# A change to a kernel

A Trainium2 kernel in raw Bass for eight cores. Each change is traced through the code before it is run; then its result is given, and at the end why.

## The inputs

From the reference program:

~~~python
kernel_name = 'mk_audio_tower_d1_tok_audfeat512_r4_d1e34b'
~~~

The reference program's inputs, by name, type and shape, before any split over the cores:

~~~text
x: float32 [32, 256, 23]
L0_tok_W: float32 [128, 115]
L0_tok_b: float32 [128]
L0_tok_gamma: float32 [128]
L0_tok_beta: float32 [128]
L0_attn_W_dq: float32 [128, 64]
L0_attn_W_uq: float32 [64, 128]
L0_attn_W_qr: float32 [64, 16]
L0_attn_W_dkv: float32 [128, 85]
L0_attn_W_ukv: float32 [85, 256]
L0_attn_W_kr: float32 [128, 16]
L0_attn_W_o: float32 [128, 128]
L0_attn_q_ln_g: float32 [64]
L0_attn_q_ln_b: float32 [64]
L0_attn_kv_ln_g: float32 [85]
L0_attn_kv_ln_b: float32 [85]
L0_ffn_gw1: float32 [128, 64]
L0_ffn_gb1: float32 [64]
L0_ffn_gw2: float32 [64, 8]
L0_ffn_gb2: float32 [8]
L0_ffn_we1: float32 [8, 128, 256]
L0_ffn_be1: float32 [8, 256]
L0_ffn_we2: float32 [8, 256, 128]
L0_ffn_be2: float32 [8, 128]
~~~

## The kernel

This version passes the check below. Parts that the changes do not touch are left out, as marked.

~~~python
from contextlib import ExitStack
import numpy as np
import concourse.bass as bass
from concourse import mybir
F32 = mybir.dt.float32
F32R = mybir.dt.float32r
BF16 = mybir.dt.bfloat16
ALU = mybir.AluOpType
ACT = mybir.ActivationFunctionType
AX = mybir.AxisListType
CORES = 8
B_ALL, T_IN, D_IN = 32, 256, 23
B = B_ALL // CORES
CTX = 5
T = T_IN - (CTX - 1)
TILE = T // 2
K_IN = CTX * D_IN
K_PAD = 120
D = 128
N_TOK = B * T
CH = 2 * T
N_CH = N_TOK // CH
CONV_CH = B_ALL * T // CH
CT = CH // TILE
HEADS, DH, R = 8, 16, 2
DQ = DH + R
Q_PROJ, KV_PROJ = D // 2, 2 * D // 3
ROT = HEADS * R
EXPERTS, HID = 8, 256
EPS = 1e-5
SCALE = float(1.0 / np.sqrt(np.float32(DQ)))
STACK = 3 * DQ
SLOT = 64
PROJ_W = 3 * D + 4 * ROT
STAT_W = D + Q_PROJ + KV_PROJ + 1
FRAME_PARTS = (1, 1, 2, 3, 3, 3, 3)
RING = 3
FOLD = 10
W_PIECES = 8
UNITS = N_CH * EXPERTS
ACTS = 8
WIDE = 256
GROUPS = ((0, 1), (1, B))
WARM = (8, 5, 8, 3, 8, 11, 6, 8, 8, 4)
BUSY = {"slots": 1, "stack": 0, "maxima": 2, "masked": 0, "values": 1, "row": 3}
PREPARED = 10
PACK = (("wdq", D, Q_PROJ), ("wdkv", D, KV_PROJ + 1), ("wkr", D, 2 * ROT), ("wo_t", D, D), ("eye", 128, 128),
        ("centre", D, D), ("wq_raw", Q_PROJ, D + 2 * ROT), ("wk_raw", KV_PROJ, 2 * D), ("q_gb", Q_PROJ, 2),
        ("kv_gb", KV_PROJ, 2))
FFN_PACK = (("be1", D, 2 * EXPERTS), ("be2", D, EXPERTS), ("gw1", D, 64), ("gb1", 64, 1), ("gw2", 65, EXPERTS))
TOKEN_PACK = (("trig", TILE, 2 * 4 * ROT), ("rank", TILE, EXPERTS))
R_EXP, R_DIFF, R_END = 2, 13, 24
def width(pack):
    return sum(cols for _, _, cols in pack)
# ... lines 55 to 63 left out
def build(nc, A, out):
    ctx = ExitStack()
    with ctx:
        def sb(name, shape, dt=F32, where=ctx):
            return where.enter_context(nc.sbuf_tensor(name, shape, dt))
        def sem(name):
            return ctx.enter_context(nc.semaphore(name))
# ... lines 71 to 155 left out
        W, F, K = columns(pack, PACK), columns(ffn_pack, FFN_PACK), columns(token_pack, TOKEN_PACK)
# ... lines 157 to 163 left out
        ps = ctx.enter_context(nc.psum_tensor("ps", [128, 8, 512], F32))
        def bank(k, rows, cols, at=0):
            return ps[0:rows, k, at:at + cols]
        def spread_bank(n):
            return BC + (n % 2 if n > EXPERTS else 0)
        TR = 0
        Y = (0, 4, 0, 0)
        S, P, M0, M1 = 2, 4, 6, 7
        G = (0, 1)
        BC, UP = 0, 2
        def score_bank(b, k):
            return TR if (b, k) == (B - 1, 1) else S
        def score_t_bank(b, k):
            return {(B - 2, 1): TR, (B - 1, 0): S, (B - 1, 2): S}.get((b, k), P)
        DOWN = (6, 7)
        OUT = ((M0, 0), (M0, 0), (M1, 256), (M1, 256))
# ... lines 180 to 195 left out
        def relu_out(c):
            return relu_own[:, c * CH:c * CH + CH] if c < N_CH else relu_other[c % RING][:, :]
        def group_tiles(g):
            return slice(2 * GROUPS[g][0], 2 * GROUPS[g][1])
        def group(x, g):
            return x[:, GROUPS[g][0] * T:GROUPS[g][1] * T]
        def chunk(x, c):
            return x[:, c * CH:c * CH + CH]
# ... lines 204 to 233 left out
        def _(pool):
# ... lines 235 to 267 left out
                step(pool.tensor_scalar(wq_g[:, :], wq_raw, q_gb[:, 0:1], None, ALU.mult))
                step(pool.tensor_scalar(wk_g[:, :], wk_raw, kv_gb[:, 0:1], None, ALU.mult))
                assert done == PREPARED
            prepare()
            def split_weights(k):
                if k == 0:
                    pool.wait_ge(s_raw1, 16)
                n = EXPERTS * HID // W_PIECES
                cols = slice(k * n, k * n + n)
                pool.tensor_copy(w1_hi[:, cols], w1_raw[:, cols]).then_inc(s_wsplit, 1)
                pool.wait_ge(s_wsplit, 2 * k + 1)
                pool.tensor_tensor(w1_lo[:, cols], w1_raw[:, cols], w1_hi[:, cols].bitcast(F32), ALU.subtract)\
                    .then_inc(s_wsplit, 1)
            def rotate(b):
                q = b % 2
                pool.wait_ge(s_scaled, 2 * b + 2)
                ra = rope[q][:, :, :, :, :].rearrange("p t s a r -> p (t s a r)")
                pool.tensor_tensor(ra, ra, trig, ALU.mult).then_inc(s_pool, 1)
                pool.wait_ge(s_pool, b + 1)
                rr = rope[q][:, :, :, :, :].rearrange("p t s a (h r) -> p (t s) a h r", r=R)
                pool.tensor_tensor(x_tok[q][:, :, :, :, DH:].rearrange("p t s h r -> p (t s) h r"),
                                   rr[:, :, 0], rr[:, :, 1], ALU.add).then_inc(s_rope, 1)
            def causal(b, parts):
                p = b % 2
                for k in parts:
                    units, t = ((2, p1[p][:, :, :, :]), (4, p0[p][:, 0:2, :, 0:TILE]), (6, p0[p][:, 2:4, :, 0:TILE]))[k]
                    wait(pool, s_masked, 3 * b + k)
                    pool.wait_ge(s_exp, 6 * b + units)
                    pool.tensor_tensor(held[:, 0:1], held[:, 1:2], held[:, 1:2], ALU.mult)
                    v = t.rearrange("p a b q -> p (a b) q")
                    pool.affine_select(out=v, in_=v, compare_op=ALU.is_ge, fill=0.0, base=0,
                                       pattern=[[0, v.shape[1]], [1, TILE]], channel_multiplier=-1)\
                        .then_inc(s_masked, 1)
            def gate_power(c):
                pool.wait_ge(s_var2, c + 1)
                pool.tensor_tensor(st2[:, 1, :], st2[:, 3, :], half4[:, :], ALU.pow).then_inc(s_pow, 1)
            for k in range(2):
                split_weights(k)
            pool.wait_ge(s_bn, CONV_CH + 2)
            pool.tensor_scalar(group(h, 1), group(relu_own, 1), vecs[:, 8:9], vecs[:, 9:10], ALU.mult, ALU.add)\
                .then_inc(s_normed1, 1)
            pool.wait_ge(s_normed1, 1)
            pool.wait_ge(s_hs_hi, 2)
            pool.tensor_tensor(group(hs_lo, 1), group(h, 1), group(hs_hi, 1).bitcast(F32), ALU.subtract)\
                .then_inc(s_hs_lo1, 1)
            split_weights(2)
            pool.wait_ge(s_token, 16)
            rotate(0)
            for k in range(3, 6):
                split_weights(k)
            rotate(1)
            for k in range(6, W_PIECES):
                split_weights(k)
            pool.wait_ge(s_ffn_in, 16)
            pool.tensor_copy(gw1_hi[:, :], gw1).then_inc(s_gsplit, 1)
            pool.wait_ge(s_gsplit, 1)
            pool.tensor_tensor(gw1_lo[:, :], gw1, gw1_hi[:, :].bitcast(F32), ALU.subtract).then_inc(s_gsplit, 1)
            pool.memset(be2_two[:, 2 * EXPERTS:], 0.0)
            pool.tensor_copy(be2_two[:, 0:2 * EXPERTS].rearrange("p (a e) -> p a e", a=2),
                             be2.rearrange("p (a e) -> p a e", a=1).to_broadcast([D, 2, EXPERTS])).then_inc(s_be2, 1)
            for i in range(1, B):
                if i + 1 < B:
                    rotate(i + 1)
                if i >= 2:
                    causal(i - 2, (2,))
                causal(i - 1, (0, 1))
            causal(B - 2, (2,))
            causal(B - 1, (0, 1))
            gate_power(0)
            causal(B - 1, (2,))
            gate_power(1)
        @block.scalar
        def _(act):
            act.dma_start(conv_in[:, :], A["conv_in"]).then_inc(s_conv_in, 16)
            act.dma_start(pack[:, :], A["pack"]).then_inc(s_pack, 16)
            act.wait_ge(s_cell, 2)
            act.activation(warm[:, 0:1], cell[0:TILE, 1:2], ACT.Sqrt)
            act.wait_ge(s_conv_in, 16)
            for c in range(CONV_CH):
                act.wait_ge(s_conv, c + 1)
                if c >= N_CH + RING:
                    act.wait_ge(s_bn, c - RING + 1)
                act.activation(relu_out(c), bank(c % 4, D, CH), ACT.Relu, bias=conv_bias).then_inc(s_relu, 1)
                if c == 4:
                    act.wait_ge(s_pack, 16)
                    act.wait_ge(s_pool_c, 1)
                    act.activation(bq_wide[:, :], ones[0:Q_PROJ, :], ACT.Identity, scale=q_gb[:, 1:2])\
                        .then_inc(s_wide, 1)
                    act.activation(bkv_wide[:, :], ones[0:KV_PROJ, :], ACT.Identity, scale=kv_gb[:, 1:2])\
                        .then_inc(s_wide, 1)
            act.wait_ge(s_fold, 2)
            act.activation(stat_hi[:, :], bank(4, D, STAT_W), ACT.Identity).then_inc(s_fold_hi, 1)
            act.wait_ge(s_fold, 3)
            act.activation(proj_hi[:, :], bank(5, D, PROJ_W), ACT.Identity).then_inc(s_fold_hi, 1)
            act.wait_ge(s_bn, CONV_CH + 1)
            act.activation(vecs[:, 10:11], vecs[:, 3:4], ACT.Sqrt).then_inc(s_root, 1)
            act.wait_ge(s_bn, CONV_CH + 2)
            for g in range(len(GROUPS)):
                act.activation(group(hs_hi, g), group(relu_own, g), ACT.Identity, scale=vecs[:, 8:9],
                               bias=vecs[:, 9:10]).then_inc(s_hs_hi, 1)
            def square(g):
                act.wait_ge(s_stat, g + 1)
                tiles = group_tiles(g)
                act.activation(squares[:, tiles, :], ps[0:TILE, tiles, 0:STAT_W], ACT.Square).then_inc(s_square, 1)
            def token_root(g):
                act.wait_ge(s_varis, g + 1)
                tiles = group_tiles(g)
                act.activation(sums[:, :, tiles], varis[:, :, tiles], ACT.Sqrt).then_inc(s_root, 1)
            def slots_high(b):
                x, sl = x_tok[b % 2], slots[b % 2]
                act.wait_ge(s_rope, b + 1)
                act.wait_ge(s_x, 4 * (b + 1))
                wait(act, s_tr, 4 * (b - 1))
                if b == 0:
                    act.wait_ge(s_pool_c, 3 + 4 + B)
                act.activation(sl[:, :, :, :, 0:DQ].rearrange("p t s h d -> p (t s h) d"),
                               x[:, :, :, :, :].rearrange("p t s h d -> p (t s h) d"), ACT.Identity)\
                    .then_inc(s_slot_hi, 1)
                for side in range(2):
                    at = DQ * (1 + side)
                    act.activation(sl[:, :, side, :, at:at + DQ], x[:, :, side, :, :], ACT.Identity)\
                        .then_inc(s_slot_hi, 1)
            def move_stack(b, k):
                act.wait_ge(s_tr, 4 * b + 2 * k + 1)
                wait(act, s_st, 6 * (b - 2))
                act.activation(stack[b % 3][:, 1 - k, :, 0:TILE],
                               bank(TR, 2 * SLOT, 4 * TILE).rearrange("p (a b) -> p a b", a=4), ACT.Identity)\
                    .then_inc(s_tr_act, 1)
            def max_out(b):
                act.wait_ge(s_mt, b + 1)
                wait(act, s_m_dma[b % 2], 32 * (b // 2))
                act.activation(neg_max_t[b % 2][:, :], bank(S, HEADS, T), ACT.Identity).then_inc(s_mt_out, 1)
            def exp(b, u):
                half, k = u % 2, u // 2
                act.wait_ge(s_st, 6 * b + u + 1)
                if u == 0:
                    wait(act, s_pv, b - 1)
                dst = p1[b % 2][:, :, half, :] if k == 0 else p0[b % 2][:, 2 * k - 2:2 * k, half, :]
                src = bank(score_t_bank(b, k) + half, TILE, 4 * TILE if k == 0 else 2 * WIDE)\
                    .rearrange("p (a b) -> p a b", a=4 if k == 0 else 2)[:, :, 0:TILE if k == 0 else T]
                act.activation(dst, src, ACT.Exp, scale=SCALE).then_inc(s_exp, 1)
            def values_out(b):
                act.wait_ge(s_pv, b + 1)
                wait(act, s_ot, b)
                act.activation(o_sb[:, :, :], bank(M0, D, 2 * T).rearrange("p (a b) -> p a b", a=2), ACT.Identity)\
                    .then_inc(s_o_out, 1)
            def feat_out(b):
                act.wait_ge(s_nt, b + 1)
                wait(act, s_wo, b)
                act.activation(o_feat[:, :], bank(M1, D, T), ACT.Identity).then_inc(s_nt_out, 1)
            def gate_square(c):
                act.wait_ge(s_cen, c + 1)
                act.activation(sq2[:, :, :], bank(G[c], TILE, 4 * D).rearrange("p (a b) -> p a b", a=4), ACT.Square,
                               scale=float(D ** -0.5)).then_inc(s_sq2, 1)
            def gate_high(c):
                act.wait_ge(s_xt, c + 1)
                act.activation(chunk(xh, c), bank(G[c], D, CH), ACT.Identity).then_inc(s_xh, 1)
            def gate_relu(c):
                act.wait_ge(s_gate, c + 1)
                wait(act, s_logit, c)
                act.activation(gh[0:64, :], bank(G[c], 64, CH), ACT.Relu, bias=gb1).then_inc(s_gh, 1)
            def router_exp(c):
                act.wait_ge(s_router, R_END * c + R_EXP)
                act.activation(rt[0][:, :, :], rt[1][:, :, :], ACT.Exp).then_inc(s_rexp, 1)
            def router_tanh(c):
                act.wait_ge(s_router, R_END * c + R_DIFF)
                act.activation(rs[:, 4, :], rs[:, 3, :], ACT.Tanh, scale=0.5).then_inc(s_rexp, 1)
            def combine_out(c):
                act.wait_ge(s_ct, c + 1)
                act.activation(comb_t[c][:, :], bank(G[c], D, CH), ACT.Identity).then_inc(s_ct_out, 1)
            square(0)
            token_root(0)
            slots_high(0)
            square(1)
            move_stack(0, 0)
            move_stack(0, 1)
            token_root(1)
            act.activation(warm[:, 1:2], cell[0:TILE, 0:1], ACT.Exp)
            act.wait_ge(s_pick, 16)
            act.wait_ge(s_blank, 1)
            for i in range(B - 1):
                slots_high(i + 1)
                if i >= 2:
                    values_out(i - 2)
                if i == 0:
                    act.activation(pick[0:2 * EXPERTS, :, :], pick_raw[:, :, :], ACT.Identity).then_inc(s_picked, 1)
                move_stack(i + 1, 0)
                if i >= 1:
                    exp(i - 1, 0)
                    exp(i - 1, 1)
                move_stack(i + 1, 1)
                if i >= 1:
                    exp(i - 1, 2)
                if i >= 2:
                    feat_out(i - 2)
                if i >= 1:
                    exp(i - 1, 3)
                max_out(i)
                if i >= 1:
                    exp(i - 1, 4)
                    exp(i - 1, 5)
            z = B - 1
            values_out(z - 2)
            exp(z - 1, 0)
            exp(z - 1, 1)
            exp(z - 1, 2)
            exp(z - 1, 3)
            max_out(z)
            exp(z - 1, 4)
            exp(z - 1, 5)
            feat_out(z - 2)
            exp(z, 0)
            exp(z, 1)
            exp(z, 2)
            exp(z, 3)
            gate_square(0)
            exp(z, 4)
            exp(z, 5)
            gate_high(0)
            values_out(z - 1)
            gate_relu(0)
            feat_out(z - 1)
            router_exp(0)
            act.activation(warm[:, 0:1], cell[0:TILE, 0:1], ACT.Gelu)
            def gelu(n):
                e, p = n % EXPERTS, n % ACTS
                wait(act, s_down, n - ACTS + 1)
                for half in range(2):
                    act.wait_ge(s_up, 2 * n + half + 1)
                    act.activation(act_f[p][:, half, :], bank(UP + 2 * (n % 2) + half, D, CH), ACT.Gelu,
                                   bias=be1[:, 2 * e + half:2 * e + half + 1]).then_inc(s_gelu, 1)
            gelu(0)
            router_tanh(0)
            gelu(1)
            values_out(z)
            gelu(2)
            combine_out(0)
            gelu(3)
            feat_out(z)
            gelu(4)
            gelu(5)
            gate_square(1)
            gelu(6)
            gate_high(1)
            gelu(7)
            gate_relu(1)
            router_exp(1)
            for n in range(8, UNITS):
                gelu(n)
                if n == 9:
                    router_tanh(1)
                if n == 11:
                    combine_out(1)
        @block.vector
        def _(dve):
            V = nc.vector
            count = {}
            def link(ins, s=s_prep):
                count[s] = count.get(s, 0) + 1
                ins.then_inc(s, 1)
                dve.wait_ge(s, count[s])
            def newton(v, r, w, s):
                link(V.tensor_tensor(w, r, r, ALU.mult), s)
                link(V.scalar_tensor_tensor(w, w, -0.5, v, op0=ALU.mult, op1=ALU.mult), s)
                link(V.scalar_tensor_tensor(r, w, 1.5, r, op0=ALU.add, op1=ALU.mult), s)
            V.memset(idle[:, :], 0.0).then_inc(s_idle, 1)
            dve.wait_ge(s_cell, 1)
            blank = cell[:, 0:1].rearrange("p (a b) -> p a b", a=1)
            V.tensor_copy(pick[:, :, :], blank.to_broadcast([D, EXPERTS, D])).then_inc(s_blank, 1)
            V.tensor_copy(cat[:, :, 2 * EXPERTS:], blank[0:TILE].to_broadcast([TILE, CT, D - 2 * EXPERTS]))\
                .then_inc(s_blank, 1)
            dve.wait_ge(s_cell, 1)
            for x in stack_mem:
                V.tensor_copy(x[:, 8 * T:], cell[:, 0:1].to_broadcast([128, WIDE - T])).then_inc(s_blank, 1)
            dve.wait_ge(s_pack, 16)
            V.tensor_reduce(vecs[:, 11:12], wdq, AX.X, ALU.add).then_inc(s_rowsum, 1)
            V.tensor_reduce(vecs[:, 13:14], wdkv[:, 0:KV_PROJ], AX.X, ALU.add).then_inc(s_rowsum, 1)
            for c in range(CONV_CH):
                dve.wait_ge(s_relu, c + 1)
                V.bn_stats(bn[:, c, :], relu_out(c)).then_inc(s_bn, 1)
                if c == FOLD + 1:
                    dve.wait_ge(s_fold, 1)
                    V.tensor_copy(yq_t[:, :], bank(6, Q_PROJ, D)).then_inc(s_fold_lo, 1)
                    V.tensor_copy(yk_t[:, :], bank(6, KV_PROJ, D, D)).then_inc(s_fold_lo, 1)
                if c == FOLD + 2:
                    V.tensor_copy(eye_r[:, :], eye[0:TILE, 0:TILE]).then_inc(s_fold_lo, 1)
            dve.wait_ge(s_bn, CONV_CH)
            link(V.bn_aggr(bn_mv[:, :], bn[:, :, :].rearrange("p a b -> p (a b)")))
            mean, var = bn_mv[:, 0:1], bn_mv[:, 1:2]
            v, r, w, gr, neg = (vecs[:, k:k + 1] for k in (3, 4, 5, 6, 7))
            V.tensor_scalar(v, var, EPS, None, ALU.add).then_inc(s_bn, 1)
            V.tensor_scalar(neg, mean, -1.0, None, ALU.mult).then_inc(s_prep, 1)
            count[s_prep] += 1
            dve.wait_ge(s_fold_hi, 1)
            V.tensor_tensor(stat_lo[:, :], bank(4, D, STAT_W), stat_hi[:, :].bitcast(F32), ALU.subtract)\
                .then_inc(s_fold_lo, 1)
            dve.wait_ge(s_root, 1)
            link(V.reciprocal(r, vecs[:, 10:11]))
            V.tensor_tensor(gr, r, gamma, ALU.mult).then_inc(s_prep, 1)
            count[s_prep] += 1
            link(V.tensor_tensor(w, r, r, ALU.mult))
            link(V.scalar_tensor_tensor(w, w, -0.5, v, op0=ALU.mult, op1=ALU.mult))
            link(V.scalar_tensor_tensor(vecs[:, 8:9], w, 1.5, gr, op0=ALU.add, op1=ALU.mult))
            V.scalar_tensor_tensor(vecs[:, 9:10], vecs[:, 8:9], neg, beta, op0=ALU.mult, op1=ALU.add).then_inc(s_bn, 1)
            dve.wait_ge(s_bn, CONV_CH + 2)
            def token_sums(g):
# ... lines 574 to 632 left out
            def neg_maximum(b, u):
                half, k = u % 2, u // 2
                dve.wait_ge(s_score, 6 * b + u + 1)
                if u == 0:
                    wait(dve, s_mt, b - 1)
                dst = neg_max[b % 2][:, 0, half, :] if k == 0 else neg_max[b % 2][:, 1, half, 2 * k - 2:2 * k]
                src = bank(score_bank(b, k) + half, TILE, 4 * TILE if k == 0 else 2 * WIDE)\
                    .rearrange("p (a b) -> p a b", a=4 if k == 0 else 2)[:, :, 0:TILE if k == 0 else T]
                V.tensor_reduce(dst, src, AX.X, ALU.max, negate=True).then_inc(s_max, 1)
            def normalise(b):
                dve.wait_ge(s_ot, b + 1)
                wait(dve, s_nt, b)
                o = bank(M1, TILE, 512).rearrange("p (a c) -> p a c", c=32)
                V.reciprocal(o_rec[:, :, :], o[:, :, DH:DH + 1]).then_inc(s_rec, 1)
                dve.wait_ge(s_rec, b + 1)
                V.tensor_tensor(o_tok[:, :, :].rearrange("p t (a d) -> p (t a) d", d=DH), o[:, :, 0:DH],
                                o_rec[:, :, :].to_broadcast([TILE, 16, DH]), ALU.mult).then_inc(s_o_norm, 1)
            def residual(b):
                dve.wait_ge(s_wo, b + 1)
                hb = h[:, b * T:(b + 1) * T]
                V.scalar_tensor_tensor(hb, bank(OUT[b][0], D, T, OUT[b][1]), o_bias[:, :], hb, op0=ALU.add, op1=ALU.add)\
                    .then_inc(s_resid, 1)
            def gate_var(c):
                dve.wait_ge(s_sq2, c + 1)
                V.tensor_reduce(st2[:, 0, :], sq2[:, :, :], AX.X, ALU.add).then_inc(s_chain2, 1)
                dve.wait_ge(s_chain2, 4 * c + 1)
                V.tensor_scalar(st2[:, 3, :], st2[:, 0, :], EPS, None, ALU.add).then_inc(s_var2, 1)
            def gate_rstd(c):
                r, w, v = (st2[:, k, :] for k in (1, 2, 3))
                dve.wait_ge(s_pow, c + 1)
                V.tensor_tensor(w, r, r, ALU.mult).then_inc(s_chain2, 1)
                dve.wait_ge(s_chain2, 4 * c + 2)
                V.scalar_tensor_tensor(w, w, -0.5, v, op0=ALU.mult, op1=ALU.mult).then_inc(s_chain2, 1)
                dve.wait_ge(s_chain2, 4 * c + 3)
                V.scalar_tensor_tensor(r, w, 1.5, r, op0=ALU.add, op1=ALU.mult).then_inc(s_chain2, 1)
            def gate_norm(c):
                dve.wait_ge(s_chain2, 4 * c + 4)
                wait(dve, s_xt, c)
                V.tensor_tensor(xn[:, :, :], bank(G[c], TILE, 4 * D).rearrange("p (a b) -> p a b", a=4),
                                st2[:, 1, :].rearrange("p (a b) -> p a b", b=1).to_broadcast([TILE, CT, D]),
                                ALU.mult).then_inc(s_xn, 1)
            def gate_low(c):
                dve.wait_ge(s_xh, c + 1)
                V.tensor_tensor(chunk(xl, c), bank(G[c], D, CH), chunk(xh, c).bitcast(F32), ALU.subtract)\
                    .then_inc(s_xl, 1)
            def router(c, ops):
                shape = [TILE, CT, EXPERTS]
                logits = bank(G[c], TILE, CT * EXPERTS).rearrange("p (t e) -> p t e", e=EXPERTS)
                t = [x[:, :, :] for x in rt]
                r = [rs[:, k, :] for k in range(6)]
                ranks = rank.rearrange("p (a e) -> p a e", a=1).to_broadcast(shape)
                def over(v):
                    return v.rearrange("p (t a) -> p t a", a=1).to_broadcast(shape)
                def first_largest(k, v, top, sel, tmp):
                    if k == 1:
                        return V.tensor_tensor(sel, v, over(top), ALU.is_equal)
                    if k == 2:
                        return V.tensor_tensor(sel, sel, ranks, ALU.mult)
                    if k == 3:
                        return V.tensor_reduce(tmp, sel, AX.X, ALU.max)
                    return V.tensor_tensor(sel, sel, over(tmp), ALU.is_equal)
                for k in ops:
                    if k == 0:
                        dve.wait_ge(s_logit, c + 1)
                        op = V.tensor_reduce(r[0], logits, AX.X, ALU.max)
                    else:
                        dve.wait_ge(s_router, R_END * c + k)
                    if k == 1:
                        op = V.tensor_tensor(t[1], logits, over(r[0]), ALU.subtract)
                    elif k == R_EXP:
                        dve.wait_ge(s_rexp, 2 * c + 1)
                        op = V.tensor_reduce(r[0], t[0], AX.X, ALU.max)
                    elif k == 3:
                        op = V.tensor_reduce(r[2], t[0], AX.X, ALU.add)
                    elif 4 <= k < 8:
                        op = first_largest(k - 3, t[0], r[0], t[3], r[1])
                    elif k == 8:
                        op = V.scalar_tensor_tensor(t[4], t[3], -2.0, t[0], op0=ALU.mult, op1=ALU.add)
                    elif k == 9:
                        op = V.reciprocal(r[5], r[2])
                    elif k == 10:
                        op = V.tensor_reduce(r[2], t[4], AX.X, ALU.max)
                    elif k == 11:
                        op = V.tensor_tensor(r[3], r[2], r[0], ALU.subtract)
                    elif k == R_DIFF - 1:
                        op = V.tensor_tensor(r[3], r[3], r[5], ALU.mult)
                    elif R_DIFF <= k < R_DIFF + 4:
                        op = first_largest(k - R_DIFF + 1, t[4], r[2], t[5], r[1])
                    elif k == 17:
                        dve.wait_ge(s_rexp, 2 * c + 2)
                        op = V.tensor_scalar(r[1], r[4], -0.5, 0.5, ALU.mult, ALU.add)
                    elif k == 18:
                        op = V.tensor_scalar(r[2], r[4], 0.5, 0.5, ALU.mult, ALU.add)
                    elif k == 19:
                        op = V.tensor_tensor(t[0], t[3], over(r[1]), ALU.mult)
                    elif k == 20:
                        op = V.tensor_tensor(t[1], t[5], over(r[2]), ALU.mult)
                    elif k == 21:
                        op = V.tensor_tensor(t[2], t[0], t[1], ALU.add)
                    elif k == 22:
                        wait(dve, s_ct, c)
                        op = V.tensor_copy(cat[:, :, 0:EXPERTS], t[2])
                    elif k == 23:
                        op = V.tensor_tensor(cat[:, :, EXPERTS:2 * EXPERTS], t[2], cat[:, :, 0:EXPERTS].bitcast(F32), ALU.subtract)
                    op.then_inc(s_router, 1)
            V.tensor_scalar(group(h, 0), group(relu_own, 0), vecs[:, 8:9], vecs[:, 9:10], ALU.mult, ALU.add)\
                .then_inc(s_normed, 1)
            dve.wait_ge(s_normed, 1)
            dve.wait_ge(s_hs_hi, 1)
            V.tensor_tensor(group(hs_lo, 0), group(h, 0), group(hs_hi, 0).bitcast(F32), ALU.subtract)\
                .then_inc(s_hs_lo, 1)
            dve.wait_ge(s_fold_hi, 2)
            dve.wait_ge(s_fold, 4)
            V.tensor_tensor(proj_lo[:, :], bank(5, D, PROJ_W), proj_hi[:, :].bitcast(F32), ALU.subtract)\
                .then_inc(s_fold_lo, 1)
            V.tensor_copy(bias_row[:, :], bank(7, TILE, 2 * D + 2 * ROT)).then_inc(s_fold_lo, 1)
            V.tensor_copy(v_bias[:, :], bank(7, D, 1, 300)).then_inc(s_fold_lo, 1)
            token_sums(0)
            token_var(0)
            token_rstd(0)
            scale(0)
            slots_low(0)
            token_sums(1)
            move_stack(0, 0)
            token_var(1)
            move_stack(0, 1)
            token_rstd(1)
            for i in range(B - 1):
                scale(i + 1)
                neg_maximum(i, 0)
                neg_maximum(i, 1)
                slots_low(i + 1)
                neg_maximum(i, 2)
                neg_maximum(i, 3)
                move_stack(i + 1, 0)
                if i >= 2:
                    normalise(i - 2)
                neg_maximum(i, 4)
                move_stack(i + 1, 1)
                neg_maximum(i, 5)
                if i >= 2:
                    residual(i - 2)
                if i == 0:
                    dve.wait_ge(s_fold, 5)
                    V.tensor_copy(be2_hi[:, :], bank(M0, D, D, 304)).then_inc(s_be2, 1)
                    dve.wait_ge(s_be2, 2)
                    V.tensor_tensor(be2_lo[:, :], bank(M0, D, D, 304), be2_hi[:, :].bitcast(F32), ALU.subtract)\
                        .then_inc(s_be2, 1)
                    V.tensor_copy(o_bias[:, :], bank(M0, D, 1, 300)).then_inc(s_fold_lo, 1)
                    dve.wait_ge(s_fold_lo, 8)
            z = B - 1
            for u in range(6):
                neg_maximum(z, u)
            normalise(B - 3)
            residual(B - 3)
            gate_var(0)
            gate_rstd(0)
            gate_norm(0)
            gate_low(0)
            normalise(B - 2)
            router(0, range(R_EXP))
            def weigh(n):
                p = n % ACTS
                dve.wait_ge(s_gelu, 2 * n + 2)
                dve.wait_ge(s_bc, n + 1)
                share = bank(spread_bank(n), D, CH).rearrange("p (a b) -> p a b", a=1).to_broadcast([D, 2, CH])
                V.tensor_tensor(act_f[p][:, :, :], act_f[p][:, :, :], share, ALU.mult).then_inc(s_weighed, 1)
            def finish(c):
                halves = 1 + c // (N_CH - 1)
                dve.wait_ge(s_resid, B)
                dve.wait_ge(s_down, EXPERTS * (c + 1))
                for k in range(halves):
                    cols = slice(k * CH // halves, (k + 1) * CH // halves)
                    V.tensor_tensor(total[c][:, cols], bank(DOWN[c], D, CH)[:, cols], chunk(h, c)[:, cols], ALU.add)\
                        .then_inc(s_total, 1)
            router(0, range(R_EXP, R_DIFF))
            residual(B - 2)
            router(0, range(R_DIFF, R_END))
            normalise(z)
            weigh(0)
            residual(z)
            weigh(1)
            gate_var(1)
            gate_rstd(1)
            gate_norm(1)
            weigh(2)
            gate_low(1)
            weigh(3)
            router(1, range(R_EXP))
            weigh(4)
            router(1, range(R_EXP, R_DIFF))
            weigh(5)
            router(1, range(R_DIFF, R_END))
            for n in range(6, UNITS):
                weigh(n)
                if n == EXPERTS + 2:
                    finish(0)
            finish(1)
        @block.tensor
        def _(pe):
            mm = nc.tensor.matmul
            def three(dst, w_hi, w_lo, x_hi, x_lo, first=True, last=True):
                mm(dst, w_hi, x_hi, start=first, stop=False)
                mm(dst, w_hi, x_lo, start=False, stop=False)
                return mm(dst, w_lo, x_hi, start=False, stop=last)
            def fold():
                mm(bank(4, D, D), centre, eye, start=True, stop=True)
                mm(bank(4, D, Q_PROJ, D), centre, wdq, start=True, stop=True)
                mm(bank(4, D, KV_PROJ + 1, D + Q_PROJ), centre, wdkv, start=True, stop=True)\
                    .then_inc(s_fold, 1)
                pe.wait_ge(s_fold_lo, 2)
                mm(bank(5, D, D), yq_t[:, :], wq_g[:, 0:D], start=True, stop=True)
                mm(bank(5, D, 2 * D, D), yk_t[:, :], wk_g[:, :], start=True, stop=True)
                mm(bank(5, D, 2 * ROT, 3 * D), yq_t[:, :], wq_g[:, D:], start=True, stop=True)
                mm(bank(5, D, 2 * ROT, 3 * D + 2 * ROT), centre, wkr, start=True, stop=True)\
                    .then_inc(s_fold, 1)
                pe.wait_ge(s_wide, 2)
                mm(bank(7, TILE, D), bq_wide[:, :], wq_raw[:, 0:D], start=True, stop=True)
                mm(bank(7, TILE, D, D), bkv_wide[:, :], wk_raw[:, 0:D], start=True, stop=True)
                mm(bank(7, TILE, 2 * ROT, 2 * D), bq_wide[:, :], wq_raw[:, D:], start=True, stop=True)
                mm(bank(7, D, 1, 300), wk_raw[:, D:], kv_gb[:, 1:2], start=True, stop=True).then_inc(s_fold, 1)
            def keep_warm(n, k):
                for _ in range(n):
                    mm(bank(k, 128, 512), idle[:, 0:128], idle[:, :], start=True, stop=True)
            pe.wait_ge(s_idle, 1)
            keep_warm(WARM[6], M1)
            pe.wait_ge(s_conv_in, 16)
            first_of = {sum(FRAME_PARTS[:k]): s for k, s in enumerate(s_frames)}
            for c in range(CONV_CH):
                if c in first_of:
                    pe.wait_ge(first_of[c], 16)
                wait(pe, s_relu, c - 3)
                mm(bank(c % 4, D, CH), conv_w, chunk(frames, c), start=True, stop=True).then_inc(s_conv, 1)
                if c == FOLD:
                    pe.wait_ge(s_prepared, PREPARED)
                    mm(bank(6, Q_PROJ, D), wdq, centre, start=True, stop=True)
                    mm(bank(6, KV_PROJ, D, D), wdkv[:, 0:KV_PROJ], centre, start=True, stop=True).then_inc(s_fold, 1)
            fold()
            keep_warm(WARM[5], M0)
            def stat(g):
                pe.wait_ge((s_hs_lo, s_hs_lo1)[g], 1)
                pe.wait_ge(s_fold_lo, 4 if g == 0 else 7)
                tiles = group_tiles(g)
                for j in range(tiles.start, tiles.stop):
                    t = slice(j * TILE, (j + 1) * TILE)
                    last = three(bank(j, TILE, STAT_W), hs_hi[:, t], hs_lo[:, t], stat_hi[:, :], stat_lo[:, :])
# ... lines 879 to 890 left out
            def to_stack(b, k):
                if b >= 1:
                    pe.wait_ge(s_tr_act, 2 * b + k)
                    keep_warm(BUSY["slots"], TR)
                pe.wait_ge(s_slot_hi, 3 * b + 3)
                pe.wait_ge(s_slot_lo, 2 * b + 2)
# ... lines 897 to 903 left out
            def wide(b, half, side, m):
                at = (4 * side + m) * T
                return stack_mem[b % 3][SLOT * half:SLOT * half + SLOT, at:at + WIDE]
            def score(b, k):
                st, at = stack[b % 3], score_bank(b, k)
                if k == 0:
                    wait(pe, s_mt_out, b)
                    if b >= 1:
                        keep_warm(BUSY["stack"], S)
                    else:
                        pe.wait_ge(s_blank, 5)
                    pe.wait_ge(s_tr_act, 2 * b + 2)
                    pe.wait_ge(s_tr_dve, 2 * b + 2)
                if at == S:
                    wait(pe, s_max, 6 * b + (2 if b == B - 1 and k else 2 * k))
                if k == 0:
                    dst = [bank(at + half, TILE, 4 * TILE).rearrange("p (a b) -> p a b", a=4) for half in range(2)]
                    for j in range(4):
                        for half in range(2):
                            rows = slice(SLOT * half, SLOT * half + SLOT)
                            mm(dst[half][:, j], st[rows, 0, j, 0:TILE], st[rows, 1, j, 0:TILE],
                               start=j == 0, stop=False, skip_group_check=True)
                    for half in range(2):
                        mm(dst[half], eye_bf, mask, start=False, stop=True, skip_group_check=True).then_inc(s_score, 1)
                else:
                    dst = [bank(at + half, TILE, 2 * WIDE).rearrange("p (a b) -> p a b", a=2) for half in range(2)]
                    for j in range(2):
                        m = 2 * k - 2 + j
                        for half in range(2):
                            mm(dst[half][:, j], st[SLOT * half:SLOT * half + SLOT, 0, m, TILE:], wide(b, half, 1, m),
                               start=j == 0, stop=False, skip_group_check=True)
                    for half in range(2):
                        mm(dst[half][:, :, TILE:T], eye_bf, mask[:, 0:2, :], start=False, stop=True,
                           skip_group_check=True).then_inc(s_score, 1)
            def score_t(b, k, warm_up=0):
                st, at = stack[b % 3], score_t_bank(b, k)
                if k == 0:
                    pe.wait_ge(s_v, 2)
                if at == TR:
                    pe.wait_ge(s_max, 6 * B - 2)
                elif (b, k) == (B - 1, 0):
                    pe.wait_ge(s_mt_out, B)
                else:
                    wait(pe, s_exp, {(B - 2, 2): 6 * b + 2, (B - 1, 1): 6 * b, (B - 1, 2): 6 * b + 2}
                         .get((b, k), 6 * b + 2 * k))
                keep_warm(warm_up, at)
                if k == 0:
                    pe.wait_ge(s_m_dma[b % 2], 32 * (b // 2 + 1))
                for j in range(4 if k == 0 else 2):
                    m = j if k == 0 else 2 * k - 2 + j
                    for half in range(2):
                        rows = slice(SLOT * half, SLOT * half + SLOT)
                        if k == 0:
                            last = mm(bank(at + half, TILE, TILE, j * TILE), st[rows, 1, j, TILE:], st[rows, 0, j, TILE:],
                                      start=True, stop=True)
                        else:
                            last = mm(bank(at + half, TILE, WIDE, j * WIDE), st[rows, 1, m, 0:TILE], wide(b, half, 0, m),
                                      start=True, stop=True)
                        if j == (3 if k == 0 else 1):
                            last.then_inc(s_st, 1)
            def max_t(b):
                pe.wait_ge(s_max, 6 * b + 6)
                for t in range(2):
                    last = nc.tensor.transpose(bank(S, HEADS, TILE, t * TILE),
                                               neg_max[b % 2][:, t, :, :].rearrange("p a b -> p (a b)"),
                                               eye[0:TILE, 0:TILE])
                last.then_inc(s_mt, 1)
            def values(b):
                q = b % 2
                wait(pe, s_o_out if b and OUT[b - 1][0] == M1 else s_resid, b)
                if b == 0:
                    pe.wait_ge(s_fold_lo, 8)
                keep_warm(BUSY["masked"], M0)
                pe.wait_ge(s_masked, 3 * b + 3)
                pe.wait_ge(s_v, b + 1)
                o = bank(M0, D, 2 * T).rearrange("p (g t) -> p g t", g=2)
                for g in range(2):
                    for j in range(4):
                        mm(o[32 * j:32 * j + 32, g], v_ones[b][:, 0, 4 * g + j, :], p0[q][:, j, g, :],
                           start=g == 0, stop=False, skip_group_check=True)
                    for j in range(4):
                        last = mm(o[32 * j:32 * j + 32, g, TILE:], v_ones[b][:, 1, 4 * g + j, :],
                                  p1[q][:, j, g, :], start=False, stop=True, skip_group_check=True)
                last.then_inc(s_pv, 1)
            def values_t(b):
                wait(pe, s_resid if b and OUT[b - 1][0] == M1 else s_nt_out, b)
                keep_warm(BUSY["values"], M1)
                pe.wait_ge(s_o_out, b + 1)
                for t in range(2):
                    for g in range(2):
                        last = nc.tensor.transpose(bank(M1, TILE, D, (2 * t + g) * D),
                                                   o_sb[:, g, t * TILE:t * TILE + TILE], eye)
                last.then_inc(s_ot, 1)
            def normed_t(b):
                pe.wait_ge(s_o_norm, b + 1)
                for t in range(2):
                    last = nc.tensor.transpose(bank(M1, D, TILE, t * TILE), o_tok[:, t, :], eye[0:TILE, 0:TILE])
                last.then_inc(s_nt, 1)
            def output(b):
                pe.wait_ge(s_nt_out, b + 1)
                mm(bank(OUT[b][0], D, T, OUT[b][1]), wo_t, o_feat[:, :], start=True, stop=True).then_inc(s_wo, 1)
            def gate_centre(c):
                pe.wait_ge(s_resid, 2 * c + 2)
                if c == 0:
                    pe.wait_ge(s_exp, 6 * (B - 2) + 4)
                for j in range(CT):
                    t = slice(c * CH + j * TILE, c * CH + (j + 1) * TILE)
                    last = mm(bank(G[c], TILE, D, j * D), h[:, t], centre, start=True, stop=True)
                last.then_inc(s_cen, 1)
            def gate_t(c):
                pe.wait_ge(s_xn, c + 1)
                for j in range(CT):
                    last = nc.tensor.transpose(bank(G[c], D, TILE, j * TILE), xn[:, j, :], eye[0:TILE, 0:TILE])
                last.then_inc(s_xt, 1)
            def gate(c):
                pe.wait_ge(s_xl, c + 1)
                if c == 0:
                    pe.wait_ge(s_gsplit, 2)
                three(bank(G[c], 64, CH), gw1_hi[:, :], gw1_lo[:, :], chunk(xh, c), chunk(xl, c)).then_inc(s_gate, 1)
            def logits(c):
                pe.wait_ge(s_gh, c + 1)
                for j in range(CT):
                    last = mm(bank(G[c], TILE, EXPERTS, EXPERTS * j), gh[:, j * TILE:j * TILE + TILE], gw2,
                              start=True, stop=True)
                last.then_inc(s_logit, 1)
            def combine_t(c):
                pe.wait_ge(s_router, R_END * (c + 1))
                for j in range(CT):
                    last = mm(bank(G[c], D, TILE, j * TILE), cat[:, j, :], eye_r[:, :], start=True, stop=True)
                last.then_inc(s_ct, 1)
            def up(n):
                c, e = divmod(n, EXPERTS)
                if n < 2:
                    pe.wait_ge(s_exp, 6 * B - 2 * n)
                    pe.wait_ge(s_wsplit, 2 * W_PIECES)
                for half in range(2):
                    wait(pe, s_gelu, 2 * (n - 2) + half + 1)
                    cols = slice(e * HID + half * D, e * HID + half * D + D)
                    three(bank(UP + 2 * (n % 2) + half, D, CH), w1_hi[:, cols], w1_lo[:, cols],
                          chunk(xh, c), chunk(xl, c)).then_inc(s_up, 1)
            def spread(n):
                c, e = divmod(n, EXPERTS)
                pe.wait_ge(s_ct_out, c + 1)
                if n == 0:
                    pe.wait_ge(s_picked, 1)
                wait(pe, s_weighed, n - 1 if n > EXPERTS else n)
                mm(bank(spread_bank(n), D, CH), pick[:, e, :], comb_t[c][:, :], start=True, stop=True).then_inc(s_bc, 1)
            def bias(c):
                pe.wait_ge(s_be2, 3)
                pe.wait_ge(s_ct_out, c + 1)
                pe.wait_ge(*((s_o_out, B), (s_resid, B))[c])
                mm(bank(DOWN[c], D, CH), be2_hi[:, :], comb_t[c][:, :], start=True, stop=False)
                mm(bank(DOWN[c], D, CH), be2_lo[:, :], comb_t[c][:, :], start=False, stop=False)
            def down(n):
                c, e = divmod(n, EXPERTS)
                pe.wait_ge(s_raw2, 16)
                pe.wait_ge(s_weighed, n + 1)
                for half in range(2):
                    cols = slice(e * HID + half * D, e * HID + half * D + D)
                    last = mm(bank(DOWN[c], D, CH), w2[:, cols], act_f[n % ACTS][:, half, :], start=False,
                              stop=e == EXPERTS - 1 and half == 1)
                last.then_inc(s_down, 1)
            pe.wait_ge(s_relu, CONV_CH)
            stat(0)
            project(0)
            keep_warm(WARM[0], M1)
            stat(1)
            pe.wait_ge(s_v, 1)
            keep_warm(WARM[7], TR)
            to_stack(0, 0)
            project(1)
            keep_warm(WARM[1], M1)
            to_stack(0, 1)
            pe.wait_ge(s_masks, 16)
            keep_warm(WARM[2], M1)
            for i in range(B - 1):
                score(i, 0)
                if i >= 2:
                    values(i - 2)
                else:
                    keep_warm(WARM[3 + 5 * i], M1)
                score(i, 1)
                to_stack(i + 1, 0)
                if i >= 1:
                    score_t(i - 1, 0, BUSY["maxima"])
                else:
                    keep_warm(WARM[3], M1)
                if i >= 2:
                    values_t(i - 2)
                score(i, 2)
                to_stack(i + 1, 1)
                if i >= 1:
                    score_t(i - 1, 1)
                if i >= 2:
                    normed_t(i - 2)
                if i + 2 < B:
                    project(i + 2)
                max_t(i)
                if i >= 1:
                    score_t(i - 1, 2)
                if i >= 2:
                    output(i - 2)
                keep_warm(BUSY["row"], M1)
                if i == 0:
                    pe.wait_ge(s_fold_lo, 7)
                    mm(bank(M0, D, 1, 300), wo_t, v_bias[:, :], start=True, stop=True)
                    pe.wait_ge(s_be2, 1)
                    mm(bank(M0, D, D, 304), be2_two[:, :], eye,
                       start=True, stop=True).then_inc(s_fold, 1)
            z = B - 1
            score(z, 0)
            score(z, 1)
            values(z - 2)
            score_t(z - 1, 0, 2)
            score(z, 2)
            values_t(z - 2)
            score_t(z - 1, 1, 2)
            max_t(z)
            score_t(z - 1, 2, 2)
            normed_t(z - 2)
            output(z - 2)
            score_t(z, 0, 6)
            gate_centre(0)
            score_t(z, 1, 2)
            score_t(z, 2, 2)
            gate_t(0)
            values(z - 1)
            gate(0)
            values_t(z - 1)
            logits(0)
            normed_t(z - 1)
            up(0)
            output(z - 1)
            up(1)
            values(z)
            up(2)
            values_t(z)
            combine_t(0)
            up(3)
            normed_t(z)
            spread(0)
            up(4)
            output(z)
            bias(0)
            up(5)
            spread(1)
            gate_centre(1)
            down(0)
            up(6)
            spread(2)
            down(1)
            gate_t(1)
            up(7)
            spread(3)
            gate(1)
            down(2)
            logits(1)
            for n in range(3, UNITS):
                if n + 5 < UNITS:
                    up(n + 5)
                if n == 6:
                    combine_t(1)
                if n + 1 < UNITS:
                    spread(n + 1)
                if n == EXPERTS:
                    bias(1)
                down(n)
def packed(pack, arrays):
    rows = max(r for _, r, _ in pack)
    rows = 128 if rows > TILE else rows
    return np.concatenate([np.pad(arrays[n], ((0, rows - arrays[n].shape[0]), (0, cols - arrays[n].shape[1])))
                           for n, _, cols in pack], 1)
def kernel(**inputs):
    import ml_dtypes
    import concourse.bacc as bacc
    from concourse.bass_utils import run_bass_kernel_spmd as run
    a = {n: np.asarray(v) for n, v in inputs.items()}
    t = {n[len("L0_attn_"):]: v for n, v in a.items() if n.startswith("L0_attn_")}
    f = {n[len("L0_ffn_"):]: v for n, v in a.items() if n.startswith("L0_ffn_")}
    pos = np.arange(T, dtype=np.float64).reshape(2, TILE).T[:, :, None]
    cos, sin = (np.broadcast_to(x, (TILE, 2, ROT)) for x in (np.cos(pos), np.sin(pos)))
    tri = np.where(np.arange(TILE)[None, :] <= np.arange(TILE)[:, None], 0.0, -3.0e38)
    one_of = np.eye(EXPERTS, dtype=np.float32)
    common = {
        "conv_in": np.concatenate([np.pad(a["L0_tok_W"].T, ((0, D - K_IN), (0, 0))),
                                   np.stack([a["L0_tok_b"], a["L0_tok_gamma"], a["L0_tok_beta"]], 1)], 1),
        "pack": packed(PACK, {
            "wdq": t["W_dq"], "wdkv": t["W_dkv"], "wkr": t["W_kr"],
            "wo_t": t["W_o"].T.reshape(4, 2, DH, D).transpose(1, 0, 2, 3).reshape(D, D),
            "eye": np.eye(128, dtype=np.float32), "centre": (np.eye(D) - 1.0 / D).astype(np.float32),
            "wq_raw": np.concatenate([t["W_uq"], t["W_qr"]], 1),
            "wk_raw": np.concatenate([t["W_ukv"][:, :D], t["W_ukv"][:, D:].reshape(KV_PROJ, 4, 2, DH)
                                      .transpose(0, 2, 1, 3).reshape(KV_PROJ, D)], 1),
            "q_gb": np.stack([t["q_ln_g"], t["q_ln_b"]], 1), "kv_gb": np.stack([t["kv_ln_g"], t["kv_ln_b"]], 1)}),
        "ffn_pack": packed(FFN_PACK, {
            "be1": f["be1"].reshape(EXPERTS, 2, D).transpose(2, 0, 1).reshape(D, 2 * EXPERTS), "be2": f["be2"].T,
            "gw1": f["gw1"], "gb1": f["gb1"][:, None], "gw2": np.concatenate([f["gw2"], f["gb2"][None]], 0)}),
        "token_pack": packed(TOKEN_PACK, {
            "trig": np.concatenate([cos, sin, cos, sin], 2).reshape(TILE, 2 * 4 * ROT).astype(np.float32),
            "rank": np.broadcast_to(np.arange(EXPERTS, 0, -1), (TILE, EXPERTS)).astype(np.float32)}),
        "masks": np.stack([np.eye(TILE)] + [tri] * 4, 1).astype(ml_dtypes.bfloat16),
        "pick": np.broadcast_to(np.concatenate([one_of, one_of], 0)[:, :, None], (2 * EXPERTS, EXPERTS, D)),
        "we1": f["we1"].transpose(1, 0, 2).reshape(D, EXPERTS * HID),
        "we2": f["we2"].reshape(EXPERTS, 2, D, D).transpose(2, 0, 1, 3).reshape(D, EXPERTS * HID),
    }
    common = {f"in_{n}_dram": np.ascontiguousarray(v) for n, v in common.items()}
    frames = np.concatenate([a["x"][:, i:i + T].transpose(2, 0, 1) for i in range(CTX)]
                            + [np.zeros((K_PAD - K_IN, B_ALL, T), np.float32)], 0)
    per_core = []
    for core in range(CORES):
# ... lines 1214 to 1216 left out
    aps = {n[3:-5]: nc.dram_tensor(n, v.shape, mybir.dt.from_np(v.dtype), kind="ExternalInput").ap()
           for n, v in per_core[0].items()}
    out = nc.dram_tensor("out_dram", (D, N_TOK), F32, kind="ExternalOutput").ap()
# ... lines 1220 to 1223 left out
~~~

## The check

Each version is built for the chip and then run in the instruction-level simulator with its race detector on. The run must end, and the outputs must be finite and agree with the reference within bounds. A version can fail by a data race, a semaphore race, a deadlock, NaN or inf, wrong values, a read of memory that it has not written, or a refusal by the build. The simulator fills memory that was never written with NaN and refuses most reads of bytes that still belong to an earlier tile.

## Change 1, to the kernel above

~~~diff
--- before.py
+++ after.py
@@ -332,9 +332,8 @@
                     causal(i - 2, (2,))
                 causal(i - 1, (0, 1))
             causal(B - 2, (2,))
-            causal(B - 1, (0, 1))
             gate_power(0)
-            causal(B - 1, (2,))
+            causal(B - 1, (0, 1, 2))
             gate_power(1)
         @block.scalar
         def _(act):
@@ -476,17 +475,18 @@
             exp(z - 1, 4)
             exp(z - 1, 5)
             feat_out(z - 2)
+            values_out(z - 1)
+            gate_square(0)
             exp(z, 0)
             exp(z, 1)
             exp(z, 2)
             exp(z, 3)
-            gate_square(0)
+            feat_out(z - 1)
             exp(z, 4)
             exp(z, 5)
             gate_high(0)
-            values_out(z - 1)
             gate_relu(0)
-            feat_out(z - 1)
+            values_out(z)
             router_exp(0)
             act.activation(warm[:, 0:1], cell[0:TILE, 0:1], ACT.Gelu)
             def gelu(n):
@@ -499,11 +499,10 @@
             gelu(0)
             router_tanh(0)
             gelu(1)
-            values_out(z)
             gelu(2)
+            feat_out(z)
             combine_out(0)
             gelu(3)
-            feat_out(z)
             gelu(4)
             gelu(5)
             gate_square(1)
@@ -783,13 +782,14 @@
             z = B - 1
             for u in range(6):
                 neg_maximum(z, u)
-            normalise(B - 3)
-            residual(B - 3)
+            normalise(z - 2)
+            residual(z - 2)
             gate_var(0)
+            normalise(z - 1)
             gate_rstd(0)
             gate_norm(0)
+            residual(z - 1)
             gate_low(0)
-            normalise(B - 2)
             router(0, range(R_EXP))
             def weigh(n):
                 p = n % ACTS
@@ -806,9 +806,8 @@
                     V.tensor_tensor(total[c][:, cols], bank(DOWN[c], D, CH)[:, cols], chunk(h, c)[:, cols], ALU.add)\
                         .then_inc(s_total, 1)
             router(0, range(R_EXP, R_DIFF))
-            residual(B - 2)
+            normalise(z)
             router(0, range(R_DIFF, R_END))
-            normalise(z)
             weigh(0)
             residual(z)
             weigh(1)
@@ -1114,36 +1113,40 @@
             score(z, 0)
             score(z, 1)
             values(z - 2)
+            score(z, 2)
             score_t(z - 1, 0, 2)
-            score(z, 2)
             values_t(z - 2)
-            score_t(z - 1, 1, 2)
+            score_t(z - 1, 1)
+            keep_warm(2, M0)
             max_t(z)
-            score_t(z - 1, 2, 2)
+            score_t(z - 1, 2)
             normed_t(z - 2)
             output(z - 2)
-            score_t(z, 0, 6)
+            keep_warm(3, M1)
+            values(z - 1)
             gate_centre(0)
-            score_t(z, 1, 2)
-            score_t(z, 2, 2)
+            score_t(z, 0, 4)
+            values_t(z - 1)
+            score_t(z, 1, 3)
+            score_t(z, 2, 3)
+            normed_t(z - 1)
+            output(z - 1)
+            keep_warm(3, G[1])
             gate_t(0)
-            values(z - 1)
+            keep_warm(4, G[1])
             gate(0)
-            values_t(z - 1)
+            values(z)
             logits(0)
-            normed_t(z - 1)
             up(0)
-            output(z - 1)
             up(1)
-            values(z)
+            values_t(z)
             up(2)
-            values_t(z)
+            normed_t(z)
             combine_t(0)
             up(3)
-            normed_t(z)
             spread(0)
+            output(z)
             up(4)
-            output(z)
             bias(0)
             up(5)
             spread(1)
~~~

### Trace

1. Hunks in diff order.
 - Pool: `gate_power(0)` moves ahead of all of `causal(3, ·)`. Touches st2, p0, p1, s_pow, s_masked.
 - ACT tail: `values_out(2)` and `gate_square(0)` go before `exp(3,0)`, `feat_out(2)` between `exp(3,3)` and `exp(3,4)`, `values_out(3)` before `router_exp(0)`, and `feat_out(3)` after `gelu(2)`. Touches banks 0, 6, 7, o_sb, o_feat, sq2.
 - DVE tail: `normalise(2)` goes between `gate_var(0)` and `gate_rstd(0)`, `residual(2)` before `gate_low(0)`, `normalise(3)` before `router(0, 13..23)`.
 - PE tail: `score(3,2)` goes before `score_t(2,0)`. `values/values_t/normed_t/output(2)` are interleaved with `score_t(3,·)`. `values(3)` moves before `logits(0)`, with its followers shifted. New `keep_warm` calls use M0=6, M1=7 and G[1]=1, and the warm counts change.

2. Constants: B=4, z=3, banks TR=0/1, S=2/3, P=4/5. `score_t_bank` gives (2,0) P, (2,1) TR, (2,2) P, (3,0) S, (3,1) P, (3,2) S. OUT is M0, M0, M1, M1. The helper `wait` and the sync-engine lines are left out; so are the allocations, so any sharing of SBUF between buffers cannot be seen.

3. Pool. `gate_power(0)` waits s_var2>=1, which comes from `gate_var(0)` after s_sq2>=1, from ACT `gate_square(0)` after s_cen>=1, from PE `gate_centre(0)`. Does anything in that chain need s_masked above 9? PE issues `values(2)` first (s_masked>=9). Pool has finished `causal(2,(2,))` by then, which needs s_exp>=18, and exp(2,5) is ACT's 18th. No need for 10..12, so no cycle here.

4. PE `score(3,2)` waits s_max>=20 for bank S. neg_maximum(3,1) is number 20 and needs only s_score 20 from `score(3,0)`. `score_t(2,0)` waits s_exp>=12, all of batch 1, issued in the loop. `score_t(2,1)` waits s_max>=22, and neg_maximum(3,3) is number 22, the last reader of `score(3,1)` in TR. Both close.

5. `keep_warm(2, M0)` overwrites bank 6 while it holds the result of `values(1)`. Is that result still being read? `values_t(1)` before it on PE has `pe.wait_ge(s_o_out, b + 1)`, that is 2, so `values_out(1)` is complete. Residual(0)'s read was passed by `values(1)` at s_resid>=1. `output(1)` later writes with start=True. Closed.

6. `keep_warm(3, M1)` follows `output(1)`, which waited s_nt_out>=2. `feat_out(1)` has finished with bank 7, and `normed_t(1)` had waited s_o_norm>=2 for normalise(1). Output(1) itself is in bank 6 and is not harmed. Closed.

7. `values(2)` picks s_resid>=2 because OUT[1][0] is M0. This is residual(1), the reader of output(1) in bank 6. DVE runs residual(1) after neg_maximum(3,·) and normalise(1). Its s_wo>=2 depends on feat_out(1), which stands before values_out(2) on ACT. So ACT stopping at `values_out(2)` (s_pv>=3) does not block `values(2)`. Its other input, s_ot>=2, was given by values_t(1).

8. `gate_centre(0)` waits s_resid>=2 and s_exp>=16. exp(2,2) and exp(2,3), numbers 15 and 16, read banks 0 and 1. It reads h columns 0..503, while residual(2), now earlier, writes 504..755. Disjoint.

9. `score_t(3,0,4)`: s_mt_out>=4 precedes its warm-up in bank 2. max_out(3) stands between exp(2,3) and exp(2,4), and max_t(3) waited s_max>=24, so bank 3 is free too. It also needs s_m_dma[1]>=64, whose sync side is left out; `max_out(3)` is still ahead of everything moved. `score_t(3,1,3)` waits s_exp>=18, which frees P. `score_t(3,2,3)` waits s_exp>=20, which frees S after exp(3,0..1).

10. ACT against PE: `feat_out(2)` now precedes exp(3,4). It waits s_nt>=3 from `normed_t(2)`, issued after `score_t(3,2,3)`. Could that wait for exp 23? It needs only exp 20, and exp(3,1) comes before feat_out(2). `normed_t(2)` needs s_o_norm>=3 from normalise(2), whose s_ot>=3 comes from `values_t(2)`, issued right after `score_t(3,0)`. DVE reaches normalise(2) after gate_var(0), which needs only gate_square(0). No cycle.

11. Bank 7 in batch 2: values_t(2) waits s_nt_out>=2 and s_o_out>=3. Normalise(2) reads; normed_t(2) waits s_o_norm 3. Feat_out(2) reads; output(2) waits s_nt_out>=3 and writes columns 256..507. The next writer is `values_t(3)`, and OUT[2] is M1, so it waits s_resid>=3, which is residual(2). The Trainium skill's PSUM page makes any two engines on one bank and quadrant a collision, reads included. The semaphores keep each pair here apart.

12. Bank 0 between gate_centre and gate_t: only banks 2 to 5 and 7 are written, plus `keep_warm(3, G[1])` in bank 1. Bank 1's last reader was exp(2,3), already passed by gate_centre. gate_norm's read of bank 0 follows s_sq2 through s_var2, s_pow and s_chain2, so it never meets gate_square's read. `gate_t(0)` waits s_xn>=1. The second warm-up also uses bank 1 while gate_high and gate_low read bank 0. Closed.

13. DVE residual(2) before `gate_low(0)` waits s_wo>=3. output(2) stands before gate_t(0) on PE and needs feat_out(2), which is before exp(3,4) on ACT. gate_low then needs s_xh>=1, from gate_high after exp(3,5) and gate_t. Nothing points back.

14. st2: normalise(2) writes o_rec and o_tok only. gate_rstd still waits s_pow>=1, and the s_chain2 counts stay 1, 2, 3, 4. Normalise(2) waits s_nt>=2 and normalise(3) s_nt>=3, so o_tok is consumed before each rewrite. o_sb: values_out(3) waits s_ot>=3. o_feat: feat_out(2) waits s_wo>=2, feat_out(3) s_wo>=3.

15. `values(3)`: OUT[2] is M1, so it waits s_o_out>=3, the last read of bank 6. It needs s_masked>=12. Pool then runs causal(3, k=0,1,2) on s_exp>=20, 22, 24. ACT completes exp(3,5) before gate_high(0), so 24 does not depend on values(3). p0[1] and p1[1] were released for exp(3,·) by s_pv>=2.

16. ACT `values_out(3)` before router_exp(0) needs values(3), issued before logits(0). router_exp needs logits and DVE ops 0 and 1, both reachable. `up(0)` and `up(1)` wait s_exp>=24 and 22. `values_t(3)` needs s_o_out>=4, before `router_exp(0)` on ACT. `up(2)` needs gelu(0) only.

17. DVE normalise(3) now stands before router op 13. It needs s_ot>=4, and values_t(3) is before up(2) and combine_t(0), so it does not need s_router>=24. normed_t(3) precedes combine_t(0). ACT `feat_out(3)` after gelu(2) needs normed_t(3), issued after up(2), which satisfies gelu(2). `combine_out(0)` follows; combine_t(0) needs s_router>=24, and op 17 needs router_tanh(0), already behind on ACT. No cycle.

18. `up(3)` needs gelu(1); spread(0) needs s_ct_out>=1; output(3) needs s_nt_out>=4, given before combine_out(0). up(4) needs gelu(2); bias(0) waits s_o_out>=4 and starts bank 6 after its last read; up(5) needs gelu(3), after combine_out(0). weigh(0) waits s_bc>=1 and residual(3) follows output(3). The rest of the loop is unchanged.

19. Weighing. No fault of order, bank use or semaphore count is found. The riskiest new access is `keep_warm(2, M0)` over the result of values(1), closed by `pe.wait_ge(s_o_out, b + 1)` in values_t(1). The riskiest new wait chain is feat_out(2) ahead of exp(3,4), closed in step 10. What remains is SBUF sharing in unseen allocations and the sync side. The forecast is a pass.

Verdict before the run: it passes the check (chance of passing: 90 in 100).

### Result

The version passed the check. It also gave the right result on a Trainium2 chip.

## Why change 1 passed

A near version failed with a data race:

~~~text
PsumBankConflict: PSUM bank conflict (core 0): Activation READ(ps) and the earlier PE WRITE(ps) both use PSUM bank 4, partitions 0-31, and nothing orders them: the earlier instruction is PE instruction #409 and engine Activation is only synchronized with PE instructions through #397.
Prior Instruction I-1529 :  PE Matmult out=[dt.float32@ps_set+2048:[[4096, 128], [1, 512]]] in=[dt.bfloat16@idle_set:[[512, 128], [1, 512]], dt.bfloat16@idle_set:[[512, 128], [1, 128]]] start_tensor_calc=True stop_tensor_calc=True tile_size=(128, 128) tile_position=(0, 0) 
[cut]
~~~

From that version to this one:

~~~diff
--- before.py
+++ after.py
@@ -1118,10 +1118,10 @@
             values_t(z - 2)
             score_t(z - 1, 1)
-            keep_warm(2, P)
+            keep_warm(2, M0)
             max_t(z)
             score_t(z - 1, 2)
             normed_t(z - 2)
             output(z - 2)
-            keep_warm(3, S)
+            keep_warm(3, M1)
             values(z - 1)
             gate_centre(0)
~~~

The easiest place to break is the set of bare `keep_warm` calls in the PE tail. Each is a real matmul of 128 rows by 512 columns with `start=True`, and it waits on nothing, so its bank must already be free.

In the near version, `keep_warm(2, P)` stood after `score_t(z - 1, 1)`. The message names a PE write at `ps_set+2048`, which is bank 4 (4 x 512), with `idle_set` operands. Its conflict is with an Activation read that is synchronized only through PE #397, while the write is #409. Bank 4 then holds `score_t(2, 0)`. The read is likely `exp(2, 0)`, whose `act.wait_ge(s_st, 6 * b + u + 1)` orders it after the scores, but nothing holds PE back until it has read.

Here that call uses M0. `values_t(1)`, earlier on PE, has `pe.wait_ge(s_o_out, b + 1)`, so ACT has finished with bank 6.

The near version's `keep_warm(3, S)` is not shown to be a second fault. It stood after `output(1)`, which waited `s_nt_out` >= 2. That count comes from `feat_out(1)`, which stands after `max_out(3)` on ACT, so bank 2 had been read by then; that call was not run alone. M1 is safe too, because the same wait shows that `feat_out(1)` has read bank 7.

The deciding rule, that engines sharing a bank and quadrant must be ordered, comes from the message and the Trainium skill's PSUM page.

The trace in hindsight. The forecast was right. Step 5 decided it: it asked whether bank 6 was still being read and closed on the `s_o_out` wait. Step 6 did the same for bank 7, and step 12 for bank 1. The recounts hold: `s_max` 20 and 22, `s_exp` 16, 18 and 20, `s_m_dma[1]` 64. Step 9 leaned on the left-out sync side for `s_m_dma`, and every `wait(...)` count leaned on the left-out helper `wait`. Step 2 left SBUF sharing open. The pass settles that the simulator and its detector find no race or deadlock there, and the chip run gave the right result.

To carry over. When a dummy warm-up matmul is added or moved to another PSUM bank, find the last reader of that bank on another engine and the earlier PE wait that proves it has finished. A wait by that reader on PE does not hold PE back from overwriting.
